# A change to a kernel

A Trainium2 kernel in raw Bass. Each change is traced through the code before it is run; then its result is given, and at the end why.

## The inputs

The reference program's inputs, by name, type and shape:

~~~text
L0_attn_a_hidden_states: float32 [16, 1024, 256]
L0_attn_a_Wq: float32 [256, 256]
L0_attn_a_Wk: float32 [256, 256]
L0_attn_a_Wv: float32 [256, 256]
L0_attn_a_Wb: float32 [256, 4]
L0_attn_a_conv_q_w: float32 [256, 4]
L0_attn_a_conv_k_w: float32 [256, 4]
L0_attn_a_conv_v_w: float32 [256, 4]
L0_attn_a_local_w: float32 [256, 7]
L0_attn_a_mid_w: float32 [256, 25]
L0_attn_a_r_w1: float32 [312, 624]
L0_attn_a_r_b1: float32 [624]
L0_attn_a_r_w2: float32 [624, 16]
L0_attn_a_r_b2: float32 [16]
L0_attn_a_mix_w: float32 [4, 64]
L0_attn_a_onorm_w: float32 [64]
L0_attn_a_Wo: float32 [256, 256]
L0_attn_b_w_qkv: float32 [768, 256]
L0_attn_b_w_out: float32 [256, 256]
L0_ffn_slot_init: float32 [64, 256]
L0_ffn_slot_scale: float32 [64, 1]
L0_ffn_w1: float32 [128, 512]
L0_ffn_b1: float32 [128]
L0_ffn_w2: float32 [64, 128]
L0_ffn_b2: float32 [64]
L0_ffn_gru_wih: float32 [768, 256]
L0_ffn_gru_whh: float32 [768, 256]
L0_ffn_gru_bih: float32 [768]
L0_ffn_gru_bhh: float32 [768]
L0_ffn_wv: float32 [256, 256]
L0_ffn_bv: float32 [256]
L0_ffn_wo: float32 [256, 256]
L0_ffn_bo: float32 [256]
L0_ffn_tau: float32 [1]
~~~

## The kernel

This version passes the check below. Parts that the changes do not touch are left out, as marked.

~~~python
from collections import namedtuple
from contextlib import ExitStack
import numpy as np
import concourse.bass as bass
from concourse import mybir
ALU = mybir.AluOpType
ACT = mybir.ActivationFunctionType
AX = mybir.AxisListType
F32 = mybir.dt.float32
BF16 = mybir.dt.bfloat16
P = 128
SEQS, L, D = 16, 1024, 256
T = L // P
HALVES = D // P
BANK = 512
NB = L // BANK
# ... lines 17 to 29 left out
SLOTS, FH, TOPK = 64, 128, 8
# ... lines 31 to 38 left out
    def settle(ins):
        count[0] += 1
        ins.then_inc(sem, 1)
        eng.wait_ge(sem, count[0])
# ... lines 43 to 52 left out
def clear(nc, s):
    nums = sorted(x.num for x in s)
    first = nums[0]
    for here, after in zip(nums, nums[1:] + [None]):
        if after != here + 1:
            nc.sync.sem_clear(range(first, here + 1))
            first = after
def setup(nc, w, k, ps, s, ones_rows):
    with ExitStack() as tmp:
        def sb(name, shape, dt=F32):
            return tmp.enter_context(nc.sbuf_tensor(name, shape, dt))
# ... lines 64 to 86 left out
        with nc.Block() as block:
# ... lines 88 to 131 left out
            def _(pool):
                nc.gpsimd.memset(mean64[:], 1.0 / SLOTS).then_inc(s.const, 1)
                nc.gpsimd.memset(k.mhalf[:], -0.5).then_inc(s.const, 1)
                nc.gpsimd.memset(k.xn[:, :, D:D + 1], 1.0).then_inc(s.const, 1)
# ... lines 136 to 140 left out
            def _(dve):
# ... lines 142 to 150 left out
                nc.vector.tensor_scalar(mixv[:, 0, :], mixv[:, 0, :], EPS, 1.0 / DH, ALU.add, ALU.mult).then_inc(s.mix_square, 1)
# ... lines 152 to 158 left out
                settle(nc.vector.tensor_scalar(tau[:, 1:2], tau[:, 2:3], 0.1, None, ALU.add))
# ... lines 160 to 169 left out
                nc.vector.tensor_tensor(k.hbias[:], ps[0:FH, 2, 0:1], b1[:], ALU.add).then_inc(s.prepared, 1)
                dve.wait_ge(s.pe, 4)
                settle(nc.vector.tensor_tensor(k.grz[:], ps[0:SLOTS, 3, 0:2 * D], bhh[:, 0:2 * D], ALU.add))
                settle(nc.vector.tensor_tensor(k.grz[:], k.grz[:], bih[:, 0:2 * D], ALU.add))
                settle(nc.vector.tensor_tensor(k.hn[:], ps[0:SLOTS, 4, 0:D], bhh[:, 2 * D:], ALU.add))
# ... lines 175 to 179 left out
                settle(nc.vector.tensor_tensor(k.bvo[:], ps[0:SLOTS, 7, 0:D], bo[:], ALU.add))
            @block.tensor
            def _(pe):
                pe.wait_ge(s.hs, 1)
                pe.wait_ge(s.const, 3)
                for a in range(HALVES):
                    last = nc.tensor.matmul(ps[:, 0, a:a + 1], k.hs[:, a * P:(a + 1) * P], mean64[:],
                                            start=(a == 0), stop=(a == HALVES - 1), skip_group_check=True)
                last.then_inc(s.pe, 1)
                for a in range(HALVES):
                    last = nc.tensor.transpose(ps[:, 1, a * SLOTS:(a + 1) * SLOTS], k.hs[:, a * P:(a + 1) * P],
                                               k.ident[0:SLOTS, 0:SLOTS])
# ... lines 192 to 211 left out
                                            start=(a == 0), stop=(a == HALVES - 1))
                last.then_inc(s.pe, 1)
    clear(nc, s)
# ... lines 215 to 221 stand in the diff
    settle(last)
    nc.vector.tensor_scalar(k.negm[:, pair], k.mv[:, pair, 0], -1.0, None, ALU.mult).then_inc(s.var, 1)
    nc.vector.tensor_scalar(k.vare[:, pair], k.mv[:, pair, 1], EPS, None, ALU.add).then_inc(s.var, 1)
def inverse_deviations(nc, k, s, pool):
    for u in range(T // 2):
        pair = slice(2 * u, 2 * u + 2)
        pool.wait_ge(s.var, 2 * (u + 1))
# ... lines 229 to 241 stand in the diff
    for u in range(T // 2):
# ... lines 243 to 249 stand in the diff
def turn_pe(nc, k, ps, s, pe, first, n):
    pe.wait_ge(s.xn_normed, (n + 1) * (BANK // P))
    for a in range(HALVES):
        for i in range(BANK // P):
            last = nc.tensor.transpose(ps[:, first + HALVES * n + a, i * P:(i + 1) * P],
                                       k.xn[:, n * (BANK // P) + i, a * P:(a + 1) * P], k.ident[:])
        last.then_inc(s.xn_turned, 1)
def turned_act(nc, k, ps, s, act, first, n):
    act.wait_ge(s.xn_turned, HALVES * n + 1)
    nc.scalar.activation(k.xnT[:, 0, n * BANK:(n + 1) * BANK], ps[:, first + HALVES * n, :], ACT.Copy)
def turned_dve(nc, k, ps, s, dve, first, n):
    dve.wait_ge(s.xn_turned, HALVES * n + 2)
    nc.vector.tensor_copy(k.xnT[:, 1, n * BANK:(n + 1) * BANK], ps[:, first + HALVES * n + 1, :])
def next_tokens(k):
    return k.qT[:].rearrange("p a l -> p (a l)").rearrange("p (t d) -> p t d", t=T)
def next_statistics(nc, k, s, settle, u):
    pair = slice(2 * u, 2 * u + 2)
    for t in (2 * u, 2 * u + 1):
        last = nc.vector.bn_stats(k.next_stats[:, t, :], k.x0[:, t, :])
    settle(last)
    for t in (2 * u, 2 * u + 1):
        last = nc.vector.bn_aggr(k.next_mv[:, t, :], k.next_stats[:, t, :])
    settle(last)
    nc.vector.tensor_scalar(k.next_negm[:, pair], k.next_mv[:, pair, 0], -1.0, None, ALU.mult).then_inc(s.next_var, 1)
    nc.vector.tensor_scalar(k.next_vare[:, pair], k.next_mv[:, pair, 1], EPS, None, ALU.add).then_inc(s.next_var, 1)
# ... lines 275 to 282 left out
def next_normalise_tile(nc, k, t):
    return nc.scalar.activation(next_tokens(k)[:, t, :], k.x0[:, t, :], ACT.Identity, bias=k.next_shift[:, t:t + 1],
                                scale=k.next_rstd[:, t:t + 1])
# ... lines 286 to 288 left out
def turn_next_pe(nc, k, ps, s, n):
    for a in range(HALVES):
        for i in range(BANK // P):
            last = nc.tensor.transpose(ps[:, NEXT[n][a], i * P:(i + 1) * P],
                                       next_tokens(k)[:, n * (BANK // P) + i, a * P:(a + 1) * P], k.ident[:])
# ... lines 294 to 302 left out
        last = nc.tensor.matmul(ps[:, KEY_BANKS[u], :], k.wk[:, c, a * P:(a + 1) * P], k.xnT[:, c, n * BANK:(n + 1) * BANK],
                                start=(c == 0), stop=(c == HALVES - 1))
# ... lines 305 to 309 left out
def key_tap_act(nc, k, s, act, a):
# ... lines 311 to 313 left out
    nc.scalar.activation(acc[:, a, :], k.pre[:, 0, a, 0:L], ACT.Copy, scale=k.cw[:, 1, a, 0:1])
# ... lines 315 to 351 left out
        both = flat.rearrange("p (s i j) -> p s i j", i=CHUNK, j=CHUNK)
# ... lines 353 to 362 left out
        last = nc.vector.tensor_tensor(X[:, rows, solved], X[:, rows, solved], product[:, rows, solved], ALU.add)
# ... lines 364 to 366 left out
def project_and_convolve(nc, k, m, rep, pre, A, TT, bounce, ps, s, lc, io, inverse_in):
# ... lines 368 to 377 left out
    TAPS = (1, 2, 0)
# ... lines 379 to 397 left out
    with nc.Block() as block:
# ... lines 399 to 453 left out
        def _(pe):
# ... lines 455 to 469 left out
            def sums_of_squares(i):
                pe.wait_ge(s.squared, HALVES * (i + 1))
                for n in range(NB):
                    for a in range(HALVES):
                        last = nc.tensor.matmul(ps[rows(2 * n + a), ROWS[i], :], k.ones2[:],
                                                sq[i][:, a, n * BANK:(n + 1) * BANK], start=(i == 1), stop=True,
                                                skip_group_check=True)
# ... lines 477 to 565 left out
        def _(act):
# ... lines 567 to 574 left out
            def first_tap(i, a):
                act.wait_ge(s.pre, ((i - 1) * HALVES + a + 1) * NB)
                nc.scalar.activation(accs[i][:, a, :], pre[:, i % 2, a, 0:L], ACT.Copy,
                                     scale=k.cw[:, TAPS[i], a, 0:1]).then_inc(s.tap, 1)
# ... lines 579 to 618 left out
            nc.scalar.activation(by_halves(m.beta[:]), picked(0, 1), ACT.Tanh, scale=0.5).then_inc(s.tanh, 1)
# ... lines 620 to 637 left out
            act.wait_ge(lc.summed, 1)
# ... lines 639 to 648 left out
        def _(dve):
# ... lines 650 to 666 left out
            nc.vector.tensor_scalar(by_halves(m.ss[:, 0, :]), picked(0, 0), 1e-12, None, ALU.add).then_inc(s.ss, 1)
# ... lines 668 to 681 left out
            def feature_sums(i, path):
                dve.wait_ge(lc.square, i + 1)
                nc.vector.tensor_reduce(early[:, :, 3 - i, :], m.ev[:].rearrange("p t (h d) -> p t h d", h=H), AX.X, ALU.add)\
                    .then_inc(lc.summed, 1)
# ... lines 686 to 691 left out
            nc.vector.tensor_scalar(by_halves(m.ss[:, 1, :]), picked(1, 0), 1e-12, None, ALU.add).then_inc(s.ss, 1)
            substitute(nc, dve, settle, tensors, range(CHUNK // 2, CHUNK - 1)).then_inc(lc.inverse, 1)
            feature_sums(1, m.mid_tm)
            dve.wait_ge(lc.summed, 2)
# ... lines 696 to 703 left out
def delta_rule(nc, k, m, A, TT, ps, s):
# ... lines 705 to 709 left out
    with ExitStack() as tmp:
        def sb(name, shape):
            return tmp.enter_context(nc.sbuf_tensor(name, shape, F32))
# ... lines 713 to 716 left out
        S = sb("dr_s", [P, HALVES, P])
# ... lines 718 to 722 left out
        def bank(b, n, first=0):
# ... lines 724 to 733 left out
        with nc.Block() as block:
            @block.gpsimd
            def _(pool):
# ... lines 737 to 739 left out
                for t0, _, _, _, _, t in steps:
                    if t0 < T:
                        if t0 >= 2:
                            pool.wait_ge(s.summed, t0 - 1)
# ... lines 744 to 754 left out
            def _(pe):
                def busy(n, start=False):
                    for _ in range(n):
                        nc.tensor.matmul(ps[:, ST, D:2 * D], k.identb[:, 0:P], k.identb[:, 0:D], start=start, stop=True,
                                         skip_group_check=True)
                for t0, t1, t2, t3, t4, t in steps:
# ... lines 761 to 808 left out
                    if t >= 0:
# ... lines 810 to 813 left out
                        for h in range(H):
                            last = nc.tensor.matmul(ps[:, KSU, D + h * DH:D + (h + 1) * DH], TT[:, t, h * P:(h + 1) * P],
                                                    r[:, b, h * DH:(h + 1) * DH], start=False, stop=True,
                                                    skip_group_check=True)
# ... lines 818 to 830 left out
                    if t >= 0:
                        busy(8 if t < 2 else 4, start=(t == 0))
                        pe.wait_ge(s.u, t + 1)
                        if t < T - 1:
                            for a in range(HALVES):
                                last = nc.tensor.matmul(ps[:, ST, a * P:(a + 1) * P], m.k_tm[:, t, a * P:(a + 1) * P],
                                                        u[:, b, a * P:(a + 1) * P], start=(t == 0 and a == 0), stop=False,
                                                        skip_group_check=True)
                            last.then_inc(s.s_ps, 1)
                        pe.wait_ge(s.attn, 2 * (t + 1))
                        for h in range(H):
                            last = nc.tensor.matmul(ps[:, O, h * DH:(h + 1) * DH], attnT[:, b, h * P:(h + 1) * P],
                                                    u[:, b, h * DH:(h + 1) * DH], start=False, stop=True,
                                                    skip_group_check=True)
# ... lines 845 to 870 left out
            def _(dve):
# ... lines 872 to 878 left out
                for t0, t1, t2, t3, t4, t in steps:
                    b = t % 2
                    if t >= 0:
# ... lines 882 to 885 left out
                        nc.vector.tensor_tensor(r[:, b, :], r[:, b, :], m.ev[:, t, :], ALU.add).then_inc(s.r, 1)
# ... lines 887 to 918 left out
                    if t0 < T:
                        dve.wait_ge(s.products, 3 * (t0 + 1))
                        dve.wait_ge(s.square, t0 + 1)
                        feature_sums(5, squares[:, t0 % 2], t0, 4).then_inc(s.summed, 1)
# ... lines 923 to 925 left out
            def _(act):
                act.wait_ge(s.zeroed, 2)
                def square_others(t):
                    if t >= 2:
                        act.wait_ge(s.summed, t - 1)
# ... lines 931 to 968 left out
def route(nc, k, m, ps, s):
    with ExitStack() as tmp:
        def sb(name, shape):
            return tmp.enter_context(nc.sbuf_tensor(name, shape, F32))
# ... lines 973 to 981 left out
        with nc.Block() as block:
            @block.scalar
            def _(act):
# ... lines 985 to 987 left out
                for n in range(NB):
                    for c in range(HC):
# ... lines 990 to 992 left out
                        nc.scalar.activation(h1T[0:rows, c, n * BANK:(n + 1) * BANK], ps[0:rows, 2 + u % 4, :], ACT.Silu,
                                             bias=k.rb1[0:rows, c:c + 1]).then_inc(s.h1, 1)
# ... lines 995 to 1072 left out
def mix_and_project(nc, k, m, ps, s):
    with ExitStack() as tmp:
        def sb(name, shape):
            return tmp.enter_context(nc.sbuf_tensor(name, shape, F32))
# ... lines 1077 to 1080 left out
        scale = sb("mi_scale", [P, T * H])
# ... lines 1082 to 1089 left out
        with nc.Block() as block:
            @block.gpsimd
            def _(pool):
                for n in range(NB):
                    cols = slice(n * GN, (n + 1) * GN)
                    pool.wait_ge(s.scale_in, n + 1)
                    nc.gpsimd.tensor_tensor(scale[:, cols], ms[:, cols], k.mhalf[:, 0:GN], ALU.pow).then_inc(s.scale, 1)
                inverse_deviations(nc, k, s, pool)
            @block.vector
            def _(dve):
# ... lines 1100 to 1105 left out
                for n in range(NB):
                    dve.wait_ge(s.summed, n + 1)
                    nc.vector.tensor_scalar(ms[:, n * GN:(n + 1) * GN], ps[:, SUMS + n, 0:GN], EPS * EPS, None,
                                            ALU.add).then_inc(s.scale_in, 1)
# ... lines 1110 to 1114 left out
                add_with_statistics(nc, k, s, dve, settle, lambda u: ps[:, 4 + u, :], base=k.x0)
                for n in range(NB):
                    turned_dve(nc, k, ps, s, dve, 0, n)
            @block.scalar
            def _(act):
                for n in range(NB):
                    for a in range(HALVES):
                        act.wait_ge(s.mixed, HALVES * n + a + 1)
                        nc.scalar.activation(sqT[:, a, half(n)], ps[:, HALVES * n + a, :], ACT.Square,
                                             scale=k.mixc[:, a:a + 1]).then_inc(s.square, 1)
                    for a in range(HALVES):
                        nc.scalar.activation(mT[:, a, half(n)], ps[:, HALVES * n + a, :], ACT.Copy).then_inc(s.kept, 1)
                for n in range(NB):
                    act.wait_ge(s.scale, n + 1)
                    nc.scalar.activation(of(wide, n), bc(scale[:, n * GN:(n + 1) * GN], DH), ACT.Copy).then_inc(s.wide, 1)
                normalise_and_turn(nc, k, ps, s, act, 0)
            @block.tensor
            def _(pe):
                def mix(n, some):
                    for i in some:
                        pe.wait_ge(s.part, PATHS * n + i + 1)
                        for a in range(HALVES):
                            for j in range(TN):
                                last = nc.tensor.matmul(ps[:, HALVES * n + a, j * P:(j + 1) * P],
                                                        paths[i][:, n * TN + j, a * P:(a + 1) * P], k.ident[:],
                                                        start=(i == 0 and j == 0), stop=(i == PATHS - 1),
                                                        skip_group_check=True)
                            if i == PATHS - 1:
                                last.then_inc(s.mixed, 1)
                def sum_squares(n):
                    for a in range(HALVES):
                        pe.wait_ge(s.square, HALVES * n + a + 1)
                        for j in range(TN):
                            t = n * TN + j
                            last = nc.tensor.matmul(ps[:, SUMS + n, j * H + 2 * a:j * H + 2 * a + 2],
                                                    sqT[:, a, t * P:(t + 1) * P], k.ones2[:, 0:2],
                                                    start=(a == 0 and j == 0), stop=True, skip_group_check=True)
                    last.then_inc(s.summed, 1)
                def spread_scale(n):
                    pe.wait_ge(s.wide, n + 1)
                    pe.wait_ge(s.kept, HALVES * (n + 1))
                    for a in range(HALVES):
                        for j in range(TN):
                            last = nc.tensor.matmul(ps[:, HALVES * n + a, j * P:(j + 1) * P],
                                                    wide[:, n * TN + j, a * P:(a + 1) * P], k.ident[:],
                                                    start=(j == 0), stop=True, skip_group_check=True)
                        last.then_inc(s.spread, 1)
                def project(n):
                    pe.wait_ge(s.ot, HALVES * (n + 1))
                    for t in range(n * TN, (n + 1) * TN):
                        for a in range(HALVES):
                            last = nc.tensor.matmul(ps[:, 4 + t // 2, (t % 2) * D:(t % 2 + 1) * D], oT[:, a, t * P:(t + 1) * P],
                                                    k.wo[:, a, :], start=(t % 2 == 0 and a == 0), stop=(a == HALVES - 1),
                                                    skip_group_check=True)
# ... lines 1169 to 1180 left out
                keep_warm(nc, k, ps[:, 2, :], 12)
                turn_pe(nc, k, ps, s, pe, 0, 1)
    clear(nc, s)
def slot_ffn(nc, k, ps, s, tag, io, store=None, load=None):
    with ExitStack() as tmp:
        def sb(name, shape):
            return tmp.enter_context(nc.sbuf_tensor(name, shape, F32))
# ... lines 1188 to 1193 left out
        alphaT = sb(f"{tag}_alphat", [SLOTS, L])
        alpha_sum = sb(f"{tag}_alpha_sum", [P, SLOTS])
# ... lines 1196 to 1198 left out
        wsum = sb(f"{tag}_wsum", [SLOTS, 1])
        giT = sb(f"{tag}_git", [P, HALVES, SLOTS])
        rz = sb(f"{tag}_rz", [SLOTS, 2 * D])
        new = sb(f"{tag}_new", [SLOTS, D])
# ... lines 1203 to 1208 stand in the diff
                for n in range(NB):
                    for c in range(HALVES):
                        last = nc.tensor.matmul(ps[:, n, :], k.w1x[:, c, :], k.xnT[:, c, n * BANK:(n + 1) * BANK],
                                                start=(c == 0), stop=(c == HALVES - 1))
                    last.then_inc(s.h_ps, 1)
                nc.tensor.matmul(ps[:, 2, :], k.ident[:], k.b2[:].unsqueeze(1).to_broadcast([P, T, SLOTS]),
                                 start=True, stop=False, skip_group_check=True)
                for t in range(T):
                    pe.wait_ge(s.h, t // (BANK // P) + 1)
                    last = nc.tensor.matmul(ps[:, 2, t * SLOTS:(t + 1) * SLOTS], hT[:, t * P:(t + 1) * P], k.w2T[:],
                                            start=False, stop=True, skip_group_check=True)
                last.then_inc(s.logits, 1)
                if store is None:
                    keep_warm(nc, k, ps[:, 7, :], 30)
                else:
                    for n in range(NB):
                        turn_next_pe(nc, k, ps, s, n)
                    keep_warm(nc, k, ps[:, 3, :], 3)
                    for u in range(HALVES):
                        project_key_pe(nc, k, ps, s, pe, u)
                    keep_warm(nc, k, ps[:, 3, :], 5)
                    pe.wait_ge(s.next_kept, HALVES * NB)
                pe.wait_ge(s.alpha, 1)
                for t in range(T):
                    for a in range(HALVES):
                        last = nc.tensor.matmul(ps[:, 6, a * SLOTS:(a + 1) * SLOTS], k.xn[:, t, a * P:(a + 1) * P],
                                                alpha[:, t, :], start=(t == 0 and a == 0), stop=(t == T - 1),
                                                skip_group_check=True)
                last.then_inc(s.gathered, 1)
                pe.wait_ge(s.alpha_sum, 1)
                nc.tensor.matmul(ps[0:SLOTS, 3, 0:1], alpha_sum[:], k.xn[:, 0, D:D + 1], start=True,
                                 stop=True).then_inc(s.weighed, 1)
                for n in range(NB):
                    for i in range(BANK // P):
                        last = nc.tensor.transpose(ps[0:SLOTS, 4 + n, i * P:(i + 1) * P],
                                                   alpha[:, n * (BANK // P) + i, :], k.ident[:])
                    last.then_inc(s.at_ps, 1)
                pe.wait_ge(s.git, 1)
                if store is not None:
# ... lines 1248 to 1251 left out
                last.then_inc(s.gates, 1)
                for a in range(HALVES):
                    last = nc.tensor.matmul(ps[0:SLOTS, 1, 0:D], giT[:, a, :], k.wihT[:, a, 2 * D:],
# ... lines 1255 to 1261 stand in the diff
                        project_key_pe(nc, k, ps, s, pe, u)
                pe.wait_ge(s.mem, 1)
                for a in range(HALVES):
# ... lines 1265 to 1270 stand in the diff
                                            start=(a == 0), stop=(a == HALVES - 1))
                last.then_inc(s.values_ps, 1)
# ... lines 1273 to 1280 stand in the diff
                    turn_pe(nc, k, ps, s, pe, 4, 0)
                    keep_warm(nc, k, ps[:, 6, :], 12)
                    turn_pe(nc, k, ps, s, pe, 4, 1)
                else:
                    keep_warm(nc, k, ps[:, 7, :], 8)
            @block.scalar
            def _(act):
                for n in range(NB):
                    act.wait_ge(s.h_ps, n + 1)
                    nc.scalar.activation(hT[:, n * BANK:(n + 1) * BANK], ps[:, n, :], ACT.Gelu,
                                         bias=k.hbias[:, 0:1]).then_inc(s.h, 1)
                if store is not None:
# ... lines 1293 to 1296 left out
                if store is not None:
# ... lines 1298 to 1300 left out
                for n in range(NB):
                    act.wait_ge(s.at_ps, n + 1)
                    nc.scalar.activation(alphaT[:, n * BANK:(n + 1) * BANK], ps[0:SLOTS, 4 + n, :],
                                         ACT.Copy).then_inc(s.alphat, 1)
                act.wait_ge(s.rz_in, 1)
                nc.scalar.activation(rz[:], rz[:], ACT.Tanh, scale=0.5).then_inc(s.rz, 1)
                act.wait_ge(s.n_in, 1)
                nc.scalar.activation(new[:], new[:], ACT.Tanh).then_inc(s.n, 1)
                if store is not None:
                    for u in range(HALVES, len(KEYS)):
# ... lines 1311 to 1317 stand in the diff
                def statistics_of_next(u):
                    if store is None:
                        dve.wait_ge(io.loaded, 16)
                        next_statistics(nc, k, s, settle, u)
# ... lines 1322 to 1333 left out
                settle(nc.vector.tensor_reduce(total[:], alpha[:], AX.X, ALU.add))
                settle(nc.vector.reciprocal(total[:], total[:]))
                nc.vector.tensor_tensor(alpha[:], alpha[:], bc(total[:], SLOTS), ALU.mult).then_inc(s.alpha, 1)
                dve.wait_ge(s.alpha, 1)
                nc.vector.tensor_reduce(alpha_sum[:], alpha[:].rearrange("p t n -> p n t"), AX.X, ALU.add)\
                    .then_inc(s.alpha_sum, 1)
                dve.wait_ge(s.gathered, 1)
                nc.vector.tensor_copy(giT[:].rearrange("p a n -> p (a n)"), ps[:, 6, 0:HALVES * SLOTS]).then_inc(s.git, 1)
                dve.wait_ge(s.weighed, 1)
                settle(nc.vector.tensor_scalar(wsum[:], ps[0:SLOTS, 3, 0:1], 1e-8, None, ALU.add))
                settle(nc.vector.reciprocal(wsum[:], wsum[:]))
                statistics_of_next(0)
                dve.wait_ge(s.gates, 1)
                nc.vector.scalar_tensor_tensor(rz[:], ps[0:SLOTS, 0, :], wsum[:, 0:1], k.grz[:], ALU.mult,
                                               ALU.add).then_inc(s.rz_in, 1)
                dve.wait_ge(s.gates, 2)
                settle(nc.vector.scalar_tensor_tensor(gates_n[:], ps[0:SLOTS, 1, 0:D], wsum[:, 0:1], k.bihn[:], ALU.mult,
                                                      ALU.add))
                dve.wait_ge(s.rz, 1)
                settle(nc.vector.scalar_tensor_tensor(mem[:], rz[:, 0:D], 1.0, k.hn[:], ALU.add, ALU.mult))
                nc.vector.tensor_tensor(new[:], gates_n[:], mem[:], ALU.add).then_inc(s.n_in, 1)
                settle(nc.vector.tensor_scalar(fresh[:], rz[:, D:2 * D], -0.5, 0.5, ALU.mult, ALU.add))
                settle(nc.vector.scalar_tensor_tensor(carried[:], rz[:, D:2 * D], 1.0, k.hs[:], ALU.add, ALU.mult))
                dve.wait_ge(s.n, 1)
                settle(nc.vector.tensor_tensor(mem[:], new[:], fresh[:], ALU.mult))
                nc.vector.tensor_tensor(mem[:], mem[:], carried[:], ALU.add).then_inc(s.mem, 1)
                statistics_of_next(1)
                dve.wait_ge(s.memt_ps, 1)
                nc.vector.tensor_copy(memT[:].rearrange("p a n -> p (a n)"), ps[:, 6, 0:HALVES * SLOTS]).then_inc(s.memt, 1)
                statistics_of_next(2)
                dve.wait_ge(s.values_ps, 1)
# ... lines 1365 to 1378 stand in the diff
                    next_deviations(nc, k, s, pool)
                    inverse_deviations(nc, k, s, pool)
                else:
                    nc.gpsimd.memset(k.pre[:, :, :, 0:3], 0.0).then_inc(s.padded, 1)
            @block.sync
            def _(sp):
                if store is None:
                    sp.dma_start(k.x0[:], load).then_inc(io.loaded, 16)
                else:
                    for n in range(NB):
                        half = slice(n * (T // NB), (n + 1) * (T // NB))
                        sp.wait_ge(s.x_out, (n + 1) * (T // 2 // NB))
                        sp.dma_start(store[:, half], k.x1[:, half]).then_inc(io.stored, 16)
    clear(nc, s)
GH = 4
AG = AH // GH
NBUF = 3
RING, RING_BANK, SUM_BANK = 3, 4, 7
# ... lines 1397 to 1400 left out
RATIO = float(AD) ** -0.5
# ... lines 1402 to 1413 left out
def max_ops_before(gs, most=AG * NOPS):
# ... lines 1415 to 1420 left out
    return next(gs for gs in range(AG * NSTEPS + 1) if max_ops_before(gs, AG * NOPS + TURN_LAG) >= half_ops(h) + TURN_LAG)
# ... lines 1422 to 1435 left out
    gs = next(gs for gs in range(AG * NSTEPS) if max_ops_before(gs + 1) > op)
    return slot_uses_before(gs) + op - max_ops_before(gs) if op >= max_ops_before(0) else op
OUT_STEP = end_step(AG * NB - 2) + 3
def softmax_attention(nc, k, ps, s, stacked, ones_rows):
    with ExitStack() as tmp:
        def sb(name, shape, dt=F32):
            return tmp.enter_context(nc.sbuf_tensor(name, shape, dt))
# ... lines 1443 to 1458 left out
        def slot_of(use):
            return ps[:, 2 * (use % 2):2 * (use % 2) + 2, :]
# ... lines 1461 to 1468 left out
        pe_use, dve_use = [0], [0]
        def take(pe):
            if pe_use[0] >= 2:
                pe.wait_ge(s.slot_free, pe_use[0] - 1)
            pe_use[0] += 1
            return slot_of(pe_use[0] - 1)
        def give(dve):
            dve_use[0] += 1
            dve.wait_ge(s.slot_ready, dve_use[0])
            return slot_of(dve_use[0] - 1)
        def max_pe(pe, first, end):
            for n in range(first, end):
# ... lines 1481 to 1519 left out
        def values_pe(pe, t):
            for c in range(HALVES):
                last = nc.tensor.matmul(ps[:, 4 + t // 2, (t % 2) * D:(t % 2 + 1) * D],
                                        k.xnT[:, c, t * P:(t + 1) * P], k.wqkvT[:, c, 2 * D:3 * D],
                                        start=(t % 2 == 0 and c == 0), stop=(c == HALVES - 1),
                                        skip_group_check=True)
# ... lines 1526 to 1560 left out
        def scores_pe(pe, gs, heads):
# ... lines 1562 to 1569 left out
            for j in heads:
                use = ring_use(gs, j)
                bank = ring_bank(use)
# ... lines 1573 to 1578 left out
        def exp_act(act, gs):
# ... lines 1580 to 1583 left out
            for j in range(GH):
                act.wait_ge(s.scores, gs * GH + j + 1)
                nc.scalar.activation(pt[:, gs % 2, j, off:BANK], ring_bank(ring_use(gs, j))[:, off:], ACT.Exp,
                                     scale=RATIO).then_inc(s.ring_out, 1)
# ... lines 1588 to 1593 left out
        def sums_pe(pe, gs):
# ... lines 1595 to 1602 left out
            for j in range(GH):
                last = nc.tensor.matmul(ps[2 * AD * j:2 * AD * j + AD + 1, SUM_BANK, off:BANK], va[:, kt, g * GH + j, :],
                                        pt[:, gs % 2, j, off:BANK], start=(kt == 0),
                                        stop=(kt == (n + 1) * (BANK // P) - 1), skip_group_check=True)
# ... lines 1607 to 1612 left out
        def turn_sums_pe(pe, h):
            pe.wait_ge(s.o_out, h + 1)
            slot = take(pe)
            for i in range(BANK // P):
                last = nc.tensor.transpose(slot[:, 0, i * P:(i + 1) * P], osb[:, i * P:(i + 1) * P], k.ident[:])
            last.then_inc(s.slot_ready, 1)
        def turn_sums_dve(dve, settle, h):
            g, n = h // NB, h % NB
            bank = give(dve)[:, 0, :].rearrange("p (i j c) -> p i j c", i=BANK // P, j=GH)
            dve.sem_inc(s.osb_turned, 1)
            settle(nc.vector.reciprocal(rec[:], bank[:, :, :, AD]))
            heads = otm[:].rearrange("p t (h d) -> p t h d", h=AH)
            nc.vector.tensor_tensor(heads[:, n * (BANK // P):(n + 1) * (BANK // P), g * GH:(g + 1) * GH, :],
                                    bank[:, :, :, 0:AD], bc(rec[:], AD), ALU.mult).then_inc(s.slot_free, 1)
        def turn_out_pe(pe, n, halves):
            slot = take(pe)
            for a in halves:
                for i in range(BANK // P):
                    last = nc.tensor.transpose(slot[:, a, i * P:(i + 1) * P],
                                               otm[:, n * (BANK // P) + i, a * P:(a + 1) * P], k.ident[:])
# ... lines 1633 to 1637 left out
        def project_out_pe(pe, slot, t, halves):
            i = t % (BANK // P)
            for a in halves:
                last = nc.tensor.matmul(slot[:, i // 2, (i % 2) * D:(i % 2 + 1) * D], oT[:, a, t * P:(t + 1) * P],
                                        k.woutT[:, a, :], start=(i % 2 == 0 and a == 0), stop=(a == HALVES - 1),
                                        skip_group_check=True)
            return last
        def add_out_dve(dve, settle, slot, u):
            xs = k.x1[:, 2 * u:2 * u + 2, :].rearrange("p t d -> p (t d)")
            dve.wait_ge(s.out, u + 1)
            settle(nc.vector.tensor_tensor(xs, xs, slot[:, u % 2, :], ALU.add))
        with nc.Block() as block:
# ... lines 1650 to 1667 left out
            def _(pe):
# ... lines 1669 to 1683 left out
                for gs in range(AG * NSTEPS):
                    first, end = max_ops_before(gs), max_ops_before(gs + 1)
                    middle = (first + end + 1) // 2
# ... lines 1687 to 1689 left out
                    max_pe(pe, first, middle)
# ... lines 1691 to 1696 left out
                    if gs == OUT_STEP:
                        pe.wait_ge(s.slot_free, pe_use[0])
                        turn_out_pe(pe, 0, range(HALVES))
                    if gs == OUT_STEP + 1:
                        pe.wait_ge(s.slot_free, pe_use[0])
                        slot = take(pe)
                    if gs in (OUT_STEP + 1, OUT_STEP + 2):
                        for t in range((gs - OUT_STEP - 1) * 2, (gs - OUT_STEP) * 2):
                            last = project_out_pe(pe, slot, t, range(HALVES))
                        last.then_inc(s.out, 1)
                    if gs == OUT_STEP + 2:
                        pe.sem_inc(s.slot_ready, 1)
                        turn_out_pe(pe, 1, range(1))
                    if gs == OUT_STEP + 4:
                        pe.wait_ge(s.slot_free, pe_use[0])
                        late_slot = take(pe)
                        for t in range(BANK // P, T):
# ... lines 1714 to 1720 stand in the diff
                    last = nc.tensor.transpose(ps[:, RING_BANK, i * P:(i + 1) * P],
                                               otm[:, BANK // P + i, P:2 * P], k.ident[:])
                last.then_inc(s.turned, 1)
                pe.wait_ge(s.ot1, 1)
                for t in range(BANK // P, T):
                    last = project_out_pe(pe, late_slot, t, range(1, HALVES))
                    if t % 2:
                        last.then_inc(s.out, 1)
                turn_pe(nc, k, ps, s, pe, RING_BANK, 0)
                keep_warm(nc, k, ps[:, SUM_BANK, :], 10)
                turn_pe(nc, k, ps, s, pe, RING_BANK, 1)
            @block.scalar
            def _(act):
# ... lines 1734 to 1738 left out
                for u in range(2 * HALVES * NB + 1):
                    if u < 2 * HALVES * NB:
                        act.wait_ge(s.qk_ps, u + 1)
                        nc.scalar.activation(part(u, 0), ps[:, u % 4, :], ACT.Copy).then_inc(s.first, 1)
# ... lines 1743 to 1752 left out
                act.wait_ge(s.third, 2 * HALVES * NB)
                for gs in range(AG * NSTEPS):
                    if gs in TURNS:
                        turn_max_act(act, TURNS[gs])
# ... lines 1757 to 1763 stand in the diff
                for u in range(2 * HALVES * NB):
                    i, a, n = unit(u)
                    dve.wait_ge(s.first, u + 1)
                    nc.vector.tensor_tensor(rest[:, u, :], ps[:, u % 4, :],
                                            parts[i][:, 0, a, n * BANK:(n + 1) * BANK], ALU.subtract).then_inc(s.rest, 1)
                max_dve(dve, 0, max_ops_before(0))
                for gs in range(AG * NSTEPS):
# ... lines 1771 to 1775 left out
                    if gs == OUT_STEP:
                        turn_out_dve(dve, 0, range(HALVES))
                    if gs == OUT_STEP + 2:
                        slot = give(dve)
                        for u in (0, 1):
                            add_out_dve(dve, settle, slot, u)
# ... lines 1782 to 1798 stand in the diff
                    a, low = g // 2, (g % 2) * GH * AD
                    sp.wait_ge((s.first, s.second, s.third)[which], done)
                    for dst, src, order in ((qs, parts[0], Q_PARTS), (ks, parts[1], K_PARTS)):
                        for c in range(NCOMB):
# ... lines 1803 to 1833 left out
COMMON = "dve var rstd xn_normed xn_turned"
# ... lines 1835 to 1837 left out
SEMS = {
    "io": "loaded stored",
    "pc": "padded proj pre tap conv silu squared rows_ps rows picked tanh ss gram a turned tm blocks_out unit rep0 rep1",
    "lc": "blocks square summed conv evac turned tm zeroed rnorm inverse inverse_out turned_out",
    "dr": "inverse_in zeroed products square summed d_products d_square d_summed at_ps at5 at6 y5_ps z "
          "x_ps x10 t01 t23 y6_ps y6 t_ps t6 kq attn ks r u_ps u s_ps state o o_out",
    "ro": "feats ft_ps ft h1_ps h1 partial_ps partial logits shifted exp",
    "mi": "part mixed square kept summed scale_in scale wide spread ot out",
    "ff": "h_ps h logits shifted exp alpha gathered alpha_sum weighed at_ps alphat git gates rz_in rz n_in n mem memt_ps memt "
          "values_ps values out x_out next_var next_rstd next_normed next_turned next_kept padded key_ps key_kept",
    "sa": "const ones first second third rest qk_ps v_ps v_out slot_ready slot_free merged split m_turned m_rows0 m_rows1 scores ring_out "
          "sums o_out osb_turned pool masked stacked_late out turned ot1",
}
def sequence(nc, k, ps, s, stacked, bounce, ones_rows, store, load):
    with ExitStack() as first:
        def sf(name, shape):
            return first.enter_context(nc.sbuf_tensor(name, shape, F32))
        paths = sf("paths", [P, PATHS, T, D])
        m = named(
# ... lines 1857 to 1859 left out
            feats=k.xn[:, :, 0:FEATS],
            k_tm=k.k_tm, ev=k.x1,
# ... lines 1862 to 1864 left out
        with ExitStack() as inner:
# ... lines 1866 to 1868 left out
            with nc.sbuf_tensor("rep", [P, GROUPS, PAD + L], F32) as rep:
# ... lines 1870 to 1875 left out
    slot_ffn(nc, k, ps, s["ff"], "ffb", s["io"], store=store)
def build(nc, w, y):
    with ExitStack() as ctx:
        def sb(name, shape, dt=F32):
            return ctx.enter_context(nc.sbuf_tensor(name, shape, dt))
        ps = ctx.enter_context(nc.psum_tensor("ps", [P, 8, BANK], F32))
        k = named(
# ... lines 1883 to 1889 left out
            ident=sb("ident", [P, P]), identb=sb("identb", [P, 4 * P], BF16),
# ... lines 1891 to 1901 left out
            x0=sb("x0", [P, T, D]), x1=sb("x1", [P, T, D]), xn=sb("xn", [P, T, D + 1]), xnT=sb("xnT", [P, HALVES, L]),
            stats=sb("stats", [P, T, 6]), mv=sb("mv", [P, T, 2]), vare=sb("vare", [P, T]), negm=sb("negm", [P, T]), shift=sb("shift", [P, T]), rstd=sb("rstd", [P, T]),
# ... lines 1904 to 1981 left out
~~~

## The check

Each version is built for the chip and then run in the instruction-level simulator with its race detector on. The run must end, and the outputs must be finite and agree with the reference within bounds. A version can fail by a data race, a semaphore race, a deadlock, NaN or inf, wrong values, a read of memory that it has not written, or a refusal by the build. The simulator fills memory that was never written with NaN and refuses most reads of bytes that still belong to an earlier tile. The race detector takes semaphore waits and drains, with what follows from them, as order. Queue order serves between TensorE's matmuls and transposes, except in the row-tile case below; on another engine it does not order a compute instruction's write after an earlier compute instruction's read, whatever the distance. It also counts as data races, when nothing orders them, two engines on one PSUM bank and 32-partition quadrant, reads included; two matmuls from different row tiles of one tiling mode into one bank and quadrant; and two Pool instructions in which different Q7 cores both read or both write the same 16 partitions, the cores being counted from each operand's start partition. A wait on an engine's compute instruction covers its earlier compute instructions. Most reads of SBUF or PSUM bytes last written under another tensor's name are refused, padding included.

## Change 1, to the kernel above

~~~diff
--- before.py
+++ after.py
@@ -215,7 +215,7 @@
 def norm_statistics(nc, k, s, settle, x, u):
     pair = slice(2 * u, 2 * u + 2)
     for t in (2 * u, 2 * u + 1):
-        last = nc.vector.bn_stats(k.stats[:, t, :], x[:, t, :])
+        last = nc.vector.bn_stats(k.stats[:, t, :], x[:, t % 2, :])
     settle(last)
     for t in (2 * u, 2 * u + 1):
         last = nc.vector.bn_aggr(k.mv[:, t, :], k.stats[:, t, :])
@@ -229,13 +229,19 @@
         nc.gpsimd.tensor_tensor(k.rstd[:, pair], k.vare[:, pair], k.mhalf[:, 0:2], ALU.pow).then_inc(s.rstd, 1)
         pool.wait_ge(s.rstd, 2 * u + 1)
         nc.gpsimd.tensor_tensor(k.shift[:, pair], k.rstd[:, pair], k.negm[:, pair], ALU.mult).then_inc(s.rstd, 1)
-def normalise_tile(nc, k, x, t):
-    return nc.scalar.activation(k.xn[:, t, 0:D], x[:, t, :], ACT.Identity, bias=k.shift[:, t:t + 1],
-                                scale=k.rstd[:, t:t + 1])
-def normalise_and_turn(nc, k, ps, s, act, first):
+def tokens_of(bank):
+    return bank.rearrange("p (t d) -> p t d", t=2)
+def residual_pe(nc, k, bank, u, start=False):
+    return nc.tensor.matmul(bank, k.ident[:], k.x1[:, 2 * u:2 * u + 2, :].rearrange("p t d -> p (t d)"), start=start,
+                            stop=not start, skip_group_check=True)
+def keep_tokens_dve(nc, k, s, dve, bank, u):
+    dve.wait_ge(s.xn_normed, 2 * u + 2)
+    nc.vector.tensor_copy(k.x1[:, 2 * u:2 * u + 2, :].rearrange("p t d -> p (t d)"), bank)
+def normalise_and_turn(nc, k, ps, s, act, first, summed={}):
     for t in range(T):
         act.wait_ge(s.rstd, 2 * (t // 2 + 1))
-        normalise_tile(nc, k, k.x1, t).then_inc(s.xn_normed, 1)
+        nc.scalar.activation(k.xn[:, t, 0:D], tokens_of(summed[t // 2])[:, t % 2, :] if t // 2 in summed else k.x1[:, t, :],
+                             ACT.Identity, bias=k.shift[:, t:t + 1], scale=k.rstd[:, t:t + 1]).then_inc(s.xn_normed, 1)
         if t in (T - 3, T - 1):
             turned_act(nc, k, ps, s, act, first, t // (T - 1))
 def add_with_statistics(nc, k, s, dve, settle, out, base=None):
@@ -243,7 +249,7 @@
         dve.wait_ge(s.out, u + 1)
         xs, old = (x[:, 2 * u:2 * u + 2, :].rearrange("p t d -> p (t d)") for x in (k.x1, base or k.x1))
         settle(nc.vector.tensor_tensor(xs, old, out(u), ALU.add))
-        norm_statistics(nc, k, s, settle, k.x1, u)
+        norm_statistics(nc, k, s, settle, k.x1[:, 2 * u:2 * u + 2, :], u)
 def keep_warm(nc, k, scratch, n):
     for _ in range(n):
         nc.tensor.matmul(scratch, k.identb[:, 0:P], k.identb[:], start=True, stop=True)
@@ -1203,6 +1209,8 @@
         mem = sb(f"{tag}_mem", [SLOTS, D])
         memT = sb(f"{tag}_memt", [P, HALVES, SLOTS])
         values = sb(f"{tag}_values", [SLOTS, D])
+        def out_bank(u):
+            return ps[:, (2, 3, 0, 1)[u], :]
         with nc.Block() as block:
             @block.tensor
             def _(pe):
@@ -1255,7 +1263,10 @@
                                             start=(a == 0), stop=(a == HALVES - 1))
                 last.then_inc(s.gates, 1)
                 if store is None:
-                    keep_warm(nc, k, ps[:, 7, :], 16)
+                    residual_pe(nc, k, out_bank(0), 0, True)
+                    residual_pe(nc, k, out_bank(1), 1, True)
+                    pe.wait_ge(s.n_in, 1)
+                    residual_pe(nc, k, out_bank(2), 2, True)
                 else:
                     pe.wait_ge(s.alphat, NB)
                     for u in range(HALVES, len(KEYS)):
@@ -1265,6 +1276,8 @@
                     last = nc.tensor.transpose(ps[:, 6, a * SLOTS:(a + 1) * SLOTS], mem[:, a * P:(a + 1) * P],
                                                k.ident[0:SLOTS, 0:SLOTS])
                 last.then_inc(s.memt_ps, 1)
+                if store is None:
+                    residual_pe(nc, k, out_bank(3), 3, True)
                 pe.wait_ge(s.memt, 1)
                 for a in range(HALVES):
                     last = nc.tensor.matmul(ps[0:SLOTS, 7, 0:D], memT[:, a, :], k.wvo[:, a, :],
@@ -1273,8 +1286,9 @@
                 pe.wait_ge(s.values, 1)
                 for t in range(T):
                     pe.wait_ge(s.alphat, t // (BANK // P) + 1)
-                    last = nc.tensor.matmul(ps[:, t // 2, (t % 2) * D:(t % 2 + 1) * D], alphaT[:, t * P:(t + 1) * P],
-                                            values[:], start=(t % 2 == 0), stop=True, skip_group_check=True)
+                    last = nc.tensor.matmul(out_bank(t // 2)[:, (t % 2) * D:(t % 2 + 1) * D], alphaT[:, t * P:(t + 1) * P],
+                                            values[:], start=(t % 2 == 0 and store is not None), stop=True,
+                                            skip_group_check=True)
                     if t % 2:
                         last.then_inc(s.out, 1)
                 if store is None:
@@ -1311,7 +1325,7 @@
                         keep_key_act(nc, k, ps, s, act, u)
                         key_tap_act(nc, k, s, act, u - HALVES)
                 if store is None:
-                    normalise_and_turn(nc, k, ps, s, act, 4)
+                    normalise_and_turn(nc, k, ps, s, act, 4, {u: out_bank(u) for u in range(T // 2)})
             @block.vector
             def _(dve):
                 settle = chain_of(dve, s.dve)
@@ -1365,14 +1379,18 @@
                 nc.vector.tensor_tensor(values[:], ps[0:SLOTS, 7, 0:D], k.bvo[:], ALU.add).then_inc(s.values, 1)
                 statistics_of_next(3)
                 if store is None:
-                    add_with_statistics(nc, k, s, dve, settle, lambda u: ps[:, u, :])
+                    for u in range(T // 2):
+                        dve.wait_ge(s.out, u + 1)
+                        norm_statistics(nc, k, s, settle, tokens_of(out_bank(u)), u)
                     for n in range(NB):
+                        for u in (2 * n, 2 * n + 1):
+                            keep_tokens_dve(nc, k, s, dve, out_bank(u), u)
                         turned_dve(nc, k, ps, s, dve, 4, n)
                 else:
                     for u in range(T // 2):
                         dve.wait_ge(s.out, u + 1)
                         xs = k.x1[:, 2 * u:2 * u + 2, :].rearrange("p t d -> p (t d)")
-                        nc.vector.tensor_tensor(xs, xs, ps[:, u, :], ALU.add).then_inc(s.x_out, 1)
+                        nc.vector.tensor_tensor(xs, xs, out_bank(u), ALU.add).then_inc(s.x_out, 1)
             @block.gpsimd
             def _(pool):
                 if store is None:
@@ -1714,7 +1732,9 @@
                             project_out_pe(pe, late_slot, t, range(1))
                         pe.sem_inc(s.slot_ready, 1)
                 sums_pe(pe, AG * NSTEPS - 1)
+                residual_pe(nc, k, late_slot[:, 0, :], 2)
                 turn_sums_pe(pe, AG * NB - 1)
+                residual_pe(nc, k, late_slot[:, 1, :], 3)
                 pe.wait_ge(s.slot_free, pe_use[0])
                 pe.wait_ge(s.ring_out, ring_use(AG * NSTEPS - 1, GH - 1) + 1)
                 for i in range(BANK // P):
@@ -1757,7 +1777,8 @@
                     exp_act(act, gs)
                 act.wait_ge(s.turned, 1)
                 nc.scalar.activation(oT[:, 1, BANK:L], ps[:, RING_BANK, :], ACT.Copy).then_inc(s.ot1, 1)
-                normalise_and_turn(nc, k, ps, s, act, RING_BANK)
+                late_slot = slot_of(pe_use[0] - 2)
+                normalise_and_turn(nc, k, ps, s, act, RING_BANK, {u: late_slot[:, u % 2, :] for u in (2, 3)})
             @block.vector
             def _(dve):
                 settle = chain_of(dve, s.dve)
@@ -1782,17 +1803,20 @@
                         dve.sem_inc(s.slot_free, 1)
                         turn_out_dve(dve, 1, range(1))
                     if gs in (OUT_STEP + 3, OUT_STEP + 4):
-                        norm_statistics(nc, k, s, settle, k.x1, gs - OUT_STEP - 3)
+                        u = gs - OUT_STEP - 3
+                        norm_statistics(nc, k, s, settle, k.x1[:, 2 * u:2 * u + 2, :], u)
                     if gs == OUT_STEP + 4:
                         late_slot = give(dve)
                         dve.sem_inc(s.slot_free, 1)
                 sums_dve(dve, AG * NB - 1)
                 turn_sums_dve(dve, settle, AG * NB - 1)
                 for u in (2, 3):
-                    add_out_dve(dve, settle, late_slot, u)
-                    norm_statistics(nc, k, s, settle, k.x1, u)
-                for n in range(NB):
-                    turned_dve(nc, k, ps, s, dve, RING_BANK, n)
+                    dve.wait_ge(s.out, u + 1)
+                    norm_statistics(nc, k, s, settle, tokens_of(late_slot[:, u % 2, :]), u)
+                turned_dve(nc, k, ps, s, dve, RING_BANK, 0)
+                for u in (2, 3):
+                    keep_tokens_dve(nc, k, s, dve, late_slot[:, u % 2, :], u)
+                turned_dve(nc, k, ps, s, dve, RING_BANK, 1)
             @block.sync
             def _(sp):
                 def stack(g, which, cols, done):
~~~

### Trace

1. Hunks in order.
- `norm_statistics`: reads `x[:, t % 2, :]`, so x is now a two-tile view.
- `normalise_and_turn`, new helpers `tokens_of`, `residual_pe`, `keep_tokens_dve`: ACT may read tiles from PSUM, PE multiplies `k.x1` by `k.ident` into a bank, and DVE copies a bank to `k.x1` after `s.xn_normed`.
- `add_with_statistics`: passes the pair slice.
- `slot_ffn`, `out_bank`: output pairs 0..3 go to banks 2, 3, 0, 1.
- `slot_ffn` PE: the 16 warm matmuls on bank 7 become residual matmuls on banks 2 and 3, a wait on `n_in`, and one on bank 0. Bank 1 follows after `memt_ps`. The output matmuls use `start` only with a store.
- `slot_ffn` ACT and DVE: normalise and statistics come from the banks, then `keep_tokens_dve`. The store path uses `out_bank`.
- `softmax_attention` PE: residuals into `late_slot` for pairs 2 and 3. ACT and DVE read `late_slot`, and DVE copies it to `k.x1` afterwards.

2. Statistics indices. For u=0, t is 0 and 1 and `t % 2` gives 0 and 1. For u=3, t is 6 and 7 and again gives 0 and 1, while `k.stats[:, t, :]` keeps the full index. The printed callers pass a pair: `k.x1[:, 2 * u:2 * u + 2, :]`, or `tokens_of(...)`, which splits 512 columns into 2 by 256. `mix_and_project` comes through `add_with_statistics`, so it also passes the pair. No index goes astray.

3. Is a normalise from PSUM legal and ordered? ACT reads fp32 from one bank, with bias and scale as `[P,1]` SBUF operands; the Trainium skill's PSUM page lets ScalarE and VectorE read PSUM. For tile 4, `act.wait_ge(s.rstd, 6)` needs Pool's work for pair 2, which needs `s.var` at 6. That increment is issued after `settle(last)` on `bn_stats`, so DVE has finished reading that bank. DVE returns to it only after `dve.wait_ge(s.xn_normed, 2 * u + 2)`: 6 for u=2, 8 for u=3, meaning both ACT reads are complete. ACT and DVE therefore never meet on one bank here.

4. Softmax residuals. `project_out_pe(pe, late_slot, t, range(1))` has start at i=0 and i=2, one per bank (`i // 2`). The other half of each bank finds clear bits and overwrites. `residual_pe(..., 2)` with `start=False` then adds over all 512 columns, and the later `range(1, HALVES)` matmuls add the second half. The sum is out + x1.
The x1 bytes of pairs 2 and 3 are written by `keep_tokens_dve`, behind `xn_normed`, hence behind `s.out` and so behind the PE reads. `add_out_dve` for u=0 and 1 touches other columns of x1.

5. Which slot does ACT name? `slot_of(pe_use[0] - 2)` depends on the count after the PE body. The tensor block stands before the scalar block, and the printed take after `late_slot` is the one in `turn_sums_pe`. One further take makes `pe_use[0] - 2` the late slot. Takes in the left-out lines of the loop cannot be seen; `late_slot` stays live through the final projections, and a second later take would reuse its banks.

6. Softmax waits. DVE runs stats 2, stats 3, `turned_dve` for n=0, keeps 2 and 3, `turned_dve` for n=1. The first turn needs `xn_turned` 2, which needs `xn_normed` 4 from pairs 0 and 1 only. ACT does its turn copy after tile 5, which needs `rstd` 6 from stats 2, already issued. The last turn needs `xn_normed` 8, which needs stats 3. None of these waits points back at the keeps, so no cycle forms.

7. `slot_ffn` bank 2, without a store. It held the logits. DVE uses them before `s.alpha`, and PE has passed `pe.wait_ge(s.alpha, 1)`. The softmax lines 1322 to 1333 are left out, but alpha is made from those logits. The residual for pair 0 comes later than that wait.

8. `slot_ffn` bank 3. Who used it last? PE writes `ps[0:SLOTS, 3, 0:1]` and increments `s.weighed`. DVE reads it: `dve.wait_ge(s.weighed, 1)`, then `settle(nc.vector.tensor_scalar(wsum[:], ps[0:SLOTS, 3, 0:1], 1e-8, None, ALU.add))`.
PE now issues `residual_pe(nc, k, out_bank(1), 1, True)`, with `out_bank(1)` = bank 3, all 128 partitions, right after the gate matmuls. Which PE wait covers the DVE read? Candidates before it are `s.alpha`, `s.alpha_sum` and `pe.wait_ge(s.git, 1)`. DVE's order is: increment `alpha_sum`, wait `gathered`, increment `git`, wait `weighed`, read bank 3. So `git` at 1 is met by an instruction issued before the read. A wait covers earlier DVE instructions, not later ones.

9. Could another link cover it? `settle` increments `s.dve`, waited on by DVE itself in the printed code. The left-out lines 1248 to 1251 follow `if store is not None:`; at least one belongs to that branch, and the rest must produce the gate matmul counted by `s.gates`. Those gate matmuls need `giT` and weights, not `wsum`: the division by weight happens later on DVE, in `rz` and `gates_n`.
The first wait that would cover the read is `pe.wait_ge(s.n_in, 1)`, since DVE increments `n_in` after `wsum`. It stands one line after the bank 3 residual. The former filler wrote bank 7, and bank 3 was not rewritten until the output matmuls after `s.values`. The new write can therefore overlap or precede the DVE read on bank 3, quadrants 0 and 1. That is both a write over a pending read and a PSUM bank conflict.

10. Remaining `slot_ffn` banks. Bank 0 held the `rz` gates and bank 1 the `n` gates; both DVE reads precede `n_in`, and the residuals for pairs 2 and 3 follow that wait. Banks 4 and 5 were read by ACT before `alphat`, and the output loop waits `alphat` before `turn_pe` reuses them. Bank 6 is read into `memT` before `s.memt`, and bank 7 into `values` before `s.values`. These close.

11. Accumulation in the same phase. Each residual starts its whole bank, and the outputs add with `start=False`, giving x1 + out. Between the residual on bank 2 and its output no other printed matmul starts there: the other residuals use banks 3, 0 and 1, transposes bank 6, values bank 7. With a store, `start=(t % 2 == 0)` is kept and `out_bank(u)` is used on both sides. Values come out right if timing permits.

12. Weighing. The softmax part holds on the printed lines; its less certain point is the slot count. In the storeless `slot_ffn`, the write of bank 3 has no semaphore path from the `wsum` read, whatever the schedule, and the detector counts unordered accesses rather than unlucky timing. Wrong numbers through a clobbered `wsum` are only possible, so the race ranks first. The forecast is a data race between TensorE's residual matmul and VectorE's read of bank 3.

Verdict before the run: it fails with a data race (chance of passing: 6 in 100).

### Result

The version failed with a data race.

~~~text
PsumBankConflict: PSUM bank conflict (core 0): PE WRITE(ps) and the earlier DVE READ(ps) both use PSUM bank 3, partitions 0-31, and nothing orders them: the earlier instruction is DVE instruction #364 and engine PE is only synchronized with DVE instructions through #363.
Prior Instruction I-2841 : DVE TensorScalarPtr wait:S[ff_weighed]>=1 out=[dt.float32@ffa_wsum_set:[[1, 64], [1, 1]]] in=[dt.float32@ps_set+1536:[[4096, 64], [1, 1]], 0.00000001] op0=AluOpType.add reverse0=False op1=AluOpType.bypass reverse1=False apply_transpose=False is_tensor_scalar_addr=False is_scalar_tensor_tensor=False is_tensor_tensor_scan=False negate_second_output=False  update:S[common0_dve]++1
Current Instruction I-2711 :  PE Matmult out=[dt.float32@ps_set+1536:[[4096, 128], [1, 512]]] in=[dt.float32@x1_set+512:[[2048, 128], [1, 512]], dt.float32@ident_set:[[128, 128], [1, 128]]] start_tensor_calc=True stop_tensor_calc=False tile_size=(128, 128) tile_position=(0, 0) 
~~~

## Trying a fix

Steps 8 and 9 found it: DVE #364 is the `wsum` read of bank 3, and `s.git` is likely the #363 that PE has reached. The PE write is `residual_pe(nc, k, out_bank(1), 1, True)`. It must follow the existing `pe.wait_ge(s.n_in, 1)`, which covers #364.

~~~diff
--- before.py
+++ after.py
@@ -1265,6 +1265,6 @@
                 if store is None:
                     residual_pe(nc, k, out_bank(0), 0, True)
+                    pe.wait_ge(s.n_in, 1)
                     residual_pe(nc, k, out_bank(1), 1, True)
-                    pe.wait_ge(s.n_in, 1)
                     residual_pe(nc, k, out_bank(2), 2, True)
                 else:
~~~

DVE increments `n_in` after reading banks 3, 0 and 1, so the wait orders all three later residuals behind those reads. Bank 2 stays early, behind `s.alpha`. No semaphore count changes, and `n_in` needs only the gates that PE has already issued, so no cycle forms. The remaining risk is a later fault hidden by this one, chiefly the slot count behind `slot_of(pe_use[0] - 2)`, which rests on left-out lines. Chance of passing: 88 in 100.

The patched version passed the check.

The run confirms the cure; the patched version was not run on a chip. No wait is added, but pair 1's residual gives up its overlap with the `n` gate work, where a wait for `rz_in` would cover the `wsum` read, so "must follow" `n_in` was too strict. The forecast's "`n_in` needs only the gates" is false: DVE first passes `dve.wait_ge(io.loaded, 16)` and `dve.wait_ge(s.rz, 1)`. Neither needs a later PE instruction on the printed lines, so there is still no cycle.

## Why change 1 failed

The check's rule decides: a wait on an engine's compute instruction covers that instruction and its earlier compute instructions. An increment raised before a read therefore leaves the read unordered. Earlier, the filler went to bank 7, and bank 3 was rewritten only behind `s.values`, raised after the read.

The result on a chip could be wrong (not run): an early write would put token values into `wsum`, and the Trainium skill's PSUM page says a simultaneous TensorE write and VectorE read of one bank and quadrant raises `PSUM_COLLISION` and corrupts readers.

The trace in hindsight. Step 8 decided it, and step 9 found `n_in` one line too late. Step 9 rested partly on left-out lines beside the gate matmuls; the message settles that they hold no covering wait. Step 5 left the softmax slot count open because of unseen takes, and step 7 left the softmax lines of `slot_ffn` unseen. The patched version, which differs only in where the bank 3 residual stands, passed, so the check finds no fault in either, nor in the banks that steps 10 and 11 closed.

To carry over. When filler matmuls on a spare PSUM bank become real writes to other banks, find the last access to each new bank by every other engine in the quadrants written, and a wait by PE, direct or through a chain of waits, on a compute instruction or an explicit drain that engine issues at or after that access. An increment raised just before the read does not serve.
